# A change to a kernel

A Trainium2 kernel in Tile. Each change is traced through the code before it is run; then its result is given, and at the end why.

## The reference

~~~python
import numpy as np
import jax
import jax.numpy as jnp
def _softmax(x, axis=-1):
    return jax.nn.softmax(x, axis=axis)
def _gelu(x):
    return jax.nn.gelu(x, approximate=True)
def _silu(x):
    return jax.nn.silu(x)
def _sigmoid(x):
    return jax.nn.sigmoid(x)
def _layernorm(x, axis=-1, eps=1e-05):
    m = jnp.mean(x, axis=axis, keepdims=True)
    v = jnp.var(x, axis=axis, keepdims=True)
    return (x - m) / jnp.sqrt(v + eps)
def _scatter_add(tgt, idx, src, axis=0):
    return tgt.at[idx].add(src)
def _segment_sum(src, seg, n):
    return jax.ops.segment_sum(src, seg, n)
kernel_name = 'mk_gnn_preln_d1_gnn_r8_1a4c0d'
def setup_inputs(seed: int=0):
    np.random.seed(seed)
    _w = jnp.asarray
    def _rec_inputs():
        import jax
        import jax.numpy as jnp
        _gk = jax.random.key(seed)
        x = -0.0005121 + 1.001 * jax.random.normal(jax.random.fold_in(_gk, 1), (6250, 64), jnp.float32)
        _s = jax.random.randint(jax.random.fold_in(_gk, 2), (100000,), 0, 6250, jnp.int32)
        _d = jax.random.randint(jax.random.fold_in(_gk, 3), (100000,), 0, 6250, jnp.int32)
        _loop = jnp.arange(6250, dtype=jnp.int32)
        src = jnp.concatenate([_s, _d, _loop])
        dst = jnp.concatenate([_d, _s, _loop])
        _o = jnp.argsort(dst, stable=True)
        src = src[_o]
        dst = dst[_o]
        edge_attr_64 = -8.16379e-05 + 0.999858 * jax.random.normal(jax.random.fold_in(_gk, 12), (206250, 64), jnp.float32)
        return (x, src, dst, edge_attr_64)
    x, src, dst, edge_attr_64 = _rec_inputs()
    def _L0_gnn_setup():
        import jax, jax.numpy as jnp
        import numpy as np
        N_NODES = 6250
        N_EDGES = 200000
        HID = 64
        key = jax.random.key(seed)
        ks = jax.random.split(key, 8)
        node_feat = jax.random.normal(ks[0], (N_NODES, HID), dtype=jnp.float32)
        edge_feat = jax.random.normal(ks[1], (N_EDGES, HID), dtype=jnp.float32)
        src = jax.random.randint(ks[2], (N_EDGES,), 0, N_NODES, dtype=jnp.int32)
        dst = jax.random.randint(ks[3], (N_EDGES,), 0, N_NODES, dtype=jnp.int32)
        s1 = 1.0 / np.sqrt(HID)
        s2 = 1.0 / np.sqrt(2 * HID)
        W1 = jax.random.uniform(ks[4], (HID, 2 * HID), jnp.float32, -s1, s1)
        b1 = jax.random.uniform(ks[5], (2 * HID,), jnp.float32, -s1, s1)
        W2 = jax.random.uniform(ks[6], (2 * HID, HID), jnp.float32, -s2, s2)
        b2 = jax.random.uniform(ks[7], (HID,), jnp.float32, -s2, s2)
        return {'node_feat': node_feat, 'edge_feat': edge_feat, 'src': src, 'dst': dst, 'W1': W1, 'b1': b1, 'W2': W2, 'b2': b2}
    _L0_gnn_all = _L0_gnn_setup()
    _L0_gnn_in = {k: v for k, v in _L0_gnn_all.items() if k in ('W1', 'b1', 'W2', 'b2')}
    del _L0_gnn_all
    return {'x': x, 'src': src, 'dst': dst, 'edge_attr_64': edge_attr_64, 'L0_gnn_W1': _L0_gnn_in['W1'], 'L0_gnn_b1': _L0_gnn_in['b1'], 'L0_gnn_W2': _L0_gnn_in['W2'], 'L0_gnn_b2': _L0_gnn_in['b2']}
def reference(x, src, dst, edge_attr_64, L0_gnn_W1, L0_gnn_b1, L0_gnn_W2, L0_gnn_b2):
    import jax
    import jax.numpy as jnp
    def _L0_gnn_ref(node_feat, edge_feat, src, dst, W1, b1, W2, b2):
        import jax, jax.numpy as jnp
        import numpy as np
        N_NODES = 6250
        N_EDGES = 200000
        HID = 64
        msg = node_feat[src] + edge_feat
        agg = jax.ops.segment_sum(msg, dst, num_segments=node_feat.shape[0])
        h = jax.nn.relu(agg @ W1 + b1)
        return h @ W2 + b2
    h = jnp.maximum(_layernorm(x, axis=-1), 0.0)
    x = x + _L0_gnn_ref(h, edge_attr_64, src, dst, L0_gnn_W1, L0_gnn_b1, L0_gnn_W2, L0_gnn_b2)
    return x
_drawn_inputs = setup_inputs
def setup_inputs(seed=0):
    import zlib
    import numpy as np
    out = dict(_drawn_inputs(seed))
    spreads = {}
    factors = {'L0_gnn_b1': 7.07, 'L0_gnn_b2': 3.761}
    for name, (base, spread) in spreads.items():
        noise = np.random.default_rng([zlib.crc32(name.encode()), seed]).standard_normal(out[name].shape)
        drawn = base * np.exp(spread * noise) if base else spread * noise
        out[name] = jnp.asarray(drawn.astype(out[name].dtype))
    for name, factor in factors.items():
        out[name] = (out[name] * factor).astype(out[name].dtype)
    return out
~~~

## The kernel

This version passes the check below. Parts that the changes do not touch are left out, as marked.

~~~python
import struct
from contextlib import ExitStack
import concourse.bass as bass
import concourse.tile as tile
from concourse import mybir
from concourse.bass import ds
from concourse.masks import make_identity
from concourse._compat import with_exitstack
F32 = mybir.dt.float32
BF16 = mybir.dt.bfloat16
I32 = mybir.dt.int32
I16 = mybir.dt.int16
U8 = mybir.dt.uint8
F8 = mybir.dt.float8e5
F32R = mybir.dt.float32r
AF = mybir.ActivationFunctionType
OP = mybir.AluOpType
AX = mybir.AxisListType
PSUM = bass.MemoryType.PSUM
P = 128
N = 6250
E = 206250
D = 64
HID = 128
EPS = 1e-5
NP = 126
J = 8
G = -(-E // (P * J))
GN = 256
GB = 2
W = 42
CN = 42
JQ = 4
JP = 3
CT = JQ * JP
CE = CT * P
CQ = JP * P
QS = (0, 9, 20, 24)
WQ = 18
QP = 32
assert WQ <= QP and JQ * QP == 128 and QS[-1] + WQ == CN
WR = 64
WR_BITS = 6
ACOLS = N + W + WR
GP = 20
GA = G - GP
EA = GA * P * J
JL = 4
assert (E - (G - 1) * P * J) <= P * JL and J % JL == 0
HI = 49
LO_BITS = 7
DST_BITS = 13
V = 3
SLOTS = 127
NX = 14
BT = 84
BN = V * BT
NW = 23
SB = 3
ST = 6
STEPS = BT // ST
FRESH = 8
# ... lines 63 to 77 stand in the diff
LAST_HOT_AT = (2, 5)
TAKE = 0
PLACE = 3
GROUPS = (1, 3)
LAST_GROUPS = (1, 5)
LAYERS = {11: 2}
LAST_LAYERS = {1: 2, 4: 2, 7: 2}
BY_VECTOR = 24
BTL = 56
PAIR = 2 * ST
WPC = 64
TILES = (NW - 1) * BT + BTL
NWIN = TILES - NX
NS = NWIN * V
IC = -(-NWIN // P)
PC = -(-IC // 2)
FAR = 16383
NC = NS // CN
CV = CN // V
assert NC * CN == NS and BN % CN == 0 and CV * V == CN and NX == CV
RC = P // JQ
NT = -(-NC // RC)
L1 = 256
NR = GN * P * J // L1 // P
Q1 = 64
QA = Q1 + P
assert Q1 % 32 == 0 and Q1 + 96 <= GA < QA
DUMP = N + 2
A8 = 8
WS = 4
WL = 2
WE = 4
MARK = 0x4300
DIGIT_BITS = 0x4200
ONE = 0x3c
TOP = 0x60
HOTS = 3
ROWS = 2
EB = 36
# ... lines 117 to 129 stand in the diff
@with_exitstack
def gnn_kernel(ctx: ExitStack, tc: tile.TileContext, x, src_t, dst_t, dst_g, edge, w1, b1, w2, b2, out):
    nc = tc.nc
    start = [b * BN - (NX * V if b > SB else 0) for b in range(NW)] + [NS]
    while start[-1] < N:
        start.append(min(start[-1] + BN, N))
    NB = len(start) - 1
    pairs = [(start[b + 1] - start[b]) // 2 for b in range(NB)]
    assert max(pairs) == NP and 2 * sum(pairs) == N
    def nodes(b):
        return start[b + 1] - start[b]
    def columns_of_block(b):
        return BN if b < NW - 1 else BTL * V
    def block_of(n):
        b = min(n // STEPS, NW - 1)
        return b, n - b * STEPS
    consts = ctx.enter_context(tc.tile_pool(name="consts", bufs=1))
    dram = ctx.enter_context(tc.tile_pool(name="dram", bufs=1, space=bass.MemoryType.DRAM))
    ps = ctx.enter_context(tc.tile_pool(name="ps", bufs=2, space=PSUM))
    work = ctx.enter_context(tc.tile_pool(name="work", bufs=2))
    small = ctx.enter_context(tc.tile_pool(name="small", bufs=1))
    table = dram.tile([HI * P, D], F32, name="table")
    packed = dram.tile([QA * P * J, 1], I32, name="packed")
    packed_1 = dram.tile([(Q1 + 1) * P * J, 1], I32, name="packed_1")
    agg = consts.tile([P, ACOLS], F32, name="sums")
    h2 = consts.tile([P, HI, 2 * D], F32R, name="h2")
    kq = consts.tile([P, 2, R, 2, 2], BF16, name="kq")
    kv = consts.tile([P, R, 2, 2], BF16, name="kv")
    hotb = consts.tile([P, HOTS, HT, (WS + WL) * A8], I32, name="hotb")
    late = ctx.enter_context(tc.tile_pool(name="late", bufs=1))
    pools = [tc.tile_pool(name=n, bufs=1, reuse_waits="tile") for n in ("lists", "other")]
    pr = pools[0].__enter__()
    order = tc.manual_schedule()
    order.__enter__()
    firsts_i = pr.tile([P, NR], I32, name="firsts_i")
    nc.sync.dma_start(firsts_i.unsqueeze(2), dst_g.rearrange("q h (r k) -> q (h r) k", k=L1)[:, :, 0:1])
    src = pr.tile([P, GA * J], I32, name="src")
    dstn = pr.tile([P, 2, P * J], I32, name="dstn")
    dst_rows = dst_g.rearrange("q h k -> (q h) k")
    nc.scalar.dma_start(src[:, :Q1 * J], src_t[:, :Q1 * J])
    nc.sync.dma_start(dstn[:Q1 + 1, 0], dst_rows[:Q1 + 1])
    firstp_i = pr.tile([1, GP + GA % 2], I32, name="firstp_i")
    nc.scalar.dma_start(firstp_i.rearrange("o (q h k) -> o q h k", h=2, k=1),
                        dst_g[GA // 2:G // 2, :, 0:1].unsqueeze(0))
    xl = consts.tile([P, HI, D], F32, tag="x", name="xl")
    nc.gpsimd.memset(xl[:, HI - 1, :], 0.0)
    thirds = [(0, 16), (16, 32), (32, HI)]
    def load_x(k, queue):
        h0, h1 = thirds[k]
        h1 = min(h1, HI - 1)
        queue.dma_start(xl[:, h0:h1, :], x[h0 * P:h1 * P, :].rearrange("(h l) d -> l h d", l=P))
    nc.sync.dma_start(xl[:N % P, HI - 1, :], x[N - N % P:, :])
    load_x(0, nc.sync)
    load_x(1, nc.sync)
    zero = small.tile([P, 1], F32, name="zero")
    nc.vector.memset(zero, 0.0)
    starts = small.tile([1, NT * RC], F32, name="starts")
    nc.vector.memset(starts, 0.0)
    ones = consts.tile([P, P], F32, name="ones")
    nc.vector.memset(ones, 1.0)
    onesb = small.tile([P, P], BF16, name="onesb")
    nc.vector.memset(onesb, 1.0)
    minus = pr.tile([P, P], BF16, name="minus")
    nc.vector.memset(minus, -1.0)
    root = small.tile([P, 1], F32, name="root")
    nc.scalar.activation(root, zero, AF.Sqrt)
    srcl = pr.tile([P, 2, P, J], I32, name="srcl")
    for part, z in ((srcl[Q1:Q1 + 32, 0], zero[Q1:Q1 + 32]), (srcl[96:, 1], zero[96:])):
        nc.scalar.activation(part.rearrange("q p j -> q (p j)"), z.to_broadcast([32, P * J]), AF.Copy,
                             bias=float(FAR << DST_BITS))
    HW = V * P
    iota_hw = pr.tile([P, IC + 1], F32, name="iota_hw")
    nc.gpsimd.iota(iota_hw, pattern=[[HW, IC + 1]], base=0, channel_multiplier=0,
                   allow_small_or_imprecise_dtypes=True)
    iota_v = pr.tile([P, P], F32, name="iota_v")
    nc.gpsimd.iota(iota_v, pattern=[[V, P]], base=-HW, channel_multiplier=0,
                   allow_small_or_imprecise_dtypes=True)
    nfirst = small.tile([P, IC], F32, name="nfirst")
    nc.gpsimd.iota(nfirst, pattern=[[HW, IC]], base=0, channel_multiplier=V,
                   allow_small_or_imprecise_dtypes=True)
# ... lines 210 to 223 left out
    for k, of in enumerate((1.0 - W, 0.5, WQ - 0.5)):
# ... lines 225 to 287 left out
    def gather(rows, source, index, op=OP.bypass):
# ... lines 289 to 300 left out
    def seek(i0, n):
        for i in range(i0, i0 + n):
            nc.scalar.activation(agg[:, junk_at:junk_at + L1 // 2].bitcast(BF16), rows_of[i], AF.Sign,
                                 bias=nhalf[:, i:i + 1], accum_out=first[:, i, 1:2])
    def place(i0, n):
        to = first[:, i0:i0 + n, 0]
        nc.vector.scalar_tensor_tensor(to, first[:, i0:i0 + n, 1], -0.5, middle[:, i0:i0 + n],
                                       op0=OP.mult, op1=OP.add)
        nc.vector.tensor_tensor(first_i[:, i0:i0 + n], to, limit[:, i0:i0 + n], op=OP.min)
# ... lines 310 to 365 left out
    def chunk_turn(t):
        relq = known.pop(("n", t)).rearrange("r (p k) -> r k p", k=JP)
        pt = ps.tile([P, JP, P], F32, tag="po", name="pdst", bufs=1)
        for k in range(JP):
            nc.tensor.transpose(pt[:, k, :], relq[:, k, :], ident)
        nc.scalar.activation(rel[:, t * RC:(t + 1) * RC].rearrange("p c q k -> p (c q) k"),
                             pt.rearrange("p k r -> p r k"), AF.Copy)
# ... lines 373 to 425 left out
        runs = [(0, own, BN), (own, BN, own)]
# ... lines 427 to 498 left out
    def norm_h(k):
        h0, h1 = thirds[k]
        nc.vector.scalar_tensor_tensor(xh[:, h0:h1], xh[:, h0:h1], 0.0, wide(rs, h0, h1), op0=OP.max, op1=OP.mult)
        nc.sync.dma_start(table.rearrange("(l h) d -> l h d", l=P)[:, h0:h1, :], xh[:, h0:h1])
# ... lines 503 to 554 left out
    seek(0, 2)
    norm_var(0)
    place(0, 2)
    norm_center(2)
    norm_var(1)
    seek(2, 2)
# ... lines 561 to 563 left out
    seek(4, 3)
# ... lines 565 to 578 left out
        part, of = slice(e * P * JL // J, (e + 1) * P * JL // J), slice((G - 1) * J + e * JL, (G - 1) * J + (e + 1) * JL)
# ... lines 580 to 707 left out
        of = fl[:, 2:4, :].rearrange("p a i -> p i a")
# ... lines 709 to 717 left out
        pick, of, one = flags["pick"], flags["of"], flags["one"]
# ... lines 719 to 775 left out
        of = work.tile([P, EB, 2, WE], BF16, name="of", bufs=1)
# ... lines 777 to 789 left out
        at, of = codes[j * HT // EB]
# ... lines 791 to 807 left out
        of = pc.bitcast(U8).rearrange("p (m h k) -> p h m k", h=WPC, k=4)
# ... lines 809 to 822 left out
    after = consts.tile([P, HI * D], F32, tag="x", name="after")
# ... lines 824 to 904 left out
        slot, b0 = next((slot, b0) for b0, b1, slot in kept if b0 <= bs[0] and bs[-1] < b1)
        return xs[slot][:pairs[bs[0]], bs[0] - b0:bs[-1] + 1 - b0]
    def mlp_add(bs):
        po = outs.pop(bs)
        for of, i in alike(bs):
            y = rows_of_x(of)
            nc.vector.tensor_tensor(y, po[:pairs[of[0]], i:i + len(of)], y, op=OP.add)
    def mlp_store(bs):
        stored.update(bs)
        for of, _ in alike(bs):
            nc.sync.dma_start(out[start[of[0]]:start[of[-1] + 1], :].rearrange("(b p k) d -> p b k d", b=len(of), k=2),
                              rows_of_x(of))
    parts_of = {}
    rows_of_h = {}
    def load_h(g):
        parts_of[g] = work.tile([P, J, D], F32, name="pfeat", bufs=ROWS)
        n = tiles_of(g)
        rows = edge[g * P * J:g * P * J + P * n, :].rearrange("(p e j) d -> e p (j d)", e=J // n, j=n)
        for e in range(J // n):
            nc.sync.dma_start(parts_of[g][e * P * n // J:(e + 1) * P * n // J, :n].rearrange("p j d -> p (j d)"),
                              rows[e])
    queue = []
    pool = [0.0]
    def fetch_h(g):
        if g >= G:
            return
        rows_of_h[g] = work.tile([P, J, D], F32, name="hrows", bufs=ROWS)
        for j in range(tiles_of(g)):
            queue.append((GATHER_US, lambda j=j: gather(
                rows_of_h[g][:, j, :], table[:, :], src_p[:, (g - GA) * J + j:(g - GA) * J + j + 1])))
        queue.append((0.0, lambda: fetched.setdefault(g, pool[0])))
    fetched = {}
    left = [1e9]
    def pool_until(us):
        while queue and pool[0] <= us and (left[0] > 0 or queue[0][0] == 0.0):
            cost, f = queue.pop(0)
            pool[0] += cost
            left[0] -= cost > 0.0
            f()
    def open_gathers(b):
        nc.gpsimd.tensor_copy(root[0:1], by_node[b][0:1, 0:1])
        left[0] = QUIET_GATHERS
        pool[0] = max(pool[0], clock((b + 1) * STEPS) + LAND_US)
    def add_rows(g):
        n = tiles_of(g)
        to = parts_of[g][:, :n]
        nc.vector.tensor_tensor(to, to, rows_of_h.pop(g)[:, :n], op=OP.add)
        fetch_h(g + ROWS)
    def features_h(g):
        read_bases(g, 1)
        sum_group(g, parts_of.pop(g))
        if g + ROWS < G:
            load_h(g + ROWS)
    fetch_pair(0)
    for g in range(GA, GA + 2):
        load_h(g)
    for i in range(7, IC):
        fetch_row(i)
    norm_scale()
    for f in unpack_pair(0):
        f()
    turn(0, P, columns(0))
    place(2, 5)
    src_merge(1)
    everything = packed.rearrange("(q k) o -> q (k o)", k=P * J)
    nc.sync.dma_start(everything[Q1:], dstn[:, 1])
    nc.sync.dma_start(everything[:Q1], dstn[:Q1, 0])
    chunk_starts(0, 2 * RC, "pc", 2)
    encode(0)
    rows_of_tiles(0)
    chunk_rows(0, 2 * RC)
    chunk_quarters(0, 2)
    chunk_numbers()
    pools[0].__exit__(None, None, None)
    ring = ctx.enter_context(pools[1]).tile([P, HI, (STEPS + FRESH) * SC], F32R, name="ring")
    def first_loads():
        src_hi = late.tile([P, GP * J], I32, tag="part", name="src_hi")
        table_rows(src_p, src_hi)
        load(0)
    before = {
# ... lines 985 to 999 stand in the diff
        90: [lambda: chunk_quarters(2, NT)],
        93: [lambda: chunk_columns(2, NT)],
        95: [lambda: chunk_index(2, NT)],
        100: [lambda: outside(0), lambda: outside(1)],
        (NW - 1) * STEPS + 8: [limits],
        (NW - 1) * STEPS + 9: [limits_found],
    }
    for k, n in enumerate(CLEARS):
        before.setdefault(n, []).append(lambda k=k: clear(k, len(CLEARS)))
    for n in range(2 * RP):
        before.setdefault(106 + 14 * n, []).append(lambda n=n: inside_rel(n))
    for k in range(3):
        before.setdefault(SPLITS[k], []).append(lambda k=k: split_upper(k))
        before.setdefault(SPLITS[k] + 1, []).append(lambda k=k: split_lower(k))
    for n, f in zip(SECOND, (second_ends, second_flags, second_ranks, second_picks, second_words, second_found, second_fetch)):
        before.setdefault(n, []).append(f)
    def deadline(c):
        return c // EB * EB // ST - EB // ST + AHEAD - 1
    turns = {}
    tops = {}
    def encoded(n):
        return ((n - AHEAD) * ST // EB + 2) * EB
    def unpack_later(n, f):
        fs = []
        before.setdefault(n, []).append(lambda: fs.extend(f()))
        for k in range(4):
            before.setdefault(n + k, []).append(lambda k=k: fs[k]())
    def turn_later(n, i, p, cols):
        for k, f in TURN:
            (turns if f in "kv" else tops).setdefault(n + k, []).append(
                {"k": lambda: turn_keys(i, p), "v": lambda: turn_values(i, p), "0": lambda: key_copies(i, 0, cols),
                 "1": lambda: key_copies(i, 1, cols), "p": lambda: value_powers(i, cols)}[f])
    for i in range(1, IC):
        c0, c1 = columns(i)[0][2], columns(i)[-1][2] + columns(i)[-1][1] - columns(i)[-1][0]
        n = min((n for n in range(deadline(c0) + 1 - TURN[-1][0]) if n % STEPS in (TURNS if i > 2 else (6,) if i < 2 else (2,)) and c1 - R <= encoded(n)),
                key=lambda n: (i > 2 and TURNS.index(n % STEPS), -n))
        if i > 1 and i % 2 == 0:
            k = 9 if i > 2 else 4
            before.setdefault(max(n - k - 16, 3), []).append(lambda i=i: i > 2 and queue.insert(
                0, (WORDS_US * 2, lambda: fetch_pair(i))))
            unpack_later(n - k, lambda i=i: unpack_pair(i))
        assert n <= (NW - 1) * STEPS + 7
        turn_later(n, i, P, columns(i))
    n = 37
    assert n + TURN[-1][0] <= deadline(SX)
    unpack_later(n - 4, lambda: unpack(2 * PC, 1, NX, second_b, NX, after[:, :3 * 2 * 2 * P // 2].bitcast(I16)
                                       .rearrange("p (a b c s) -> p a b c s", a=3, b=2, c=2)))
    turn_later(n, 2 * PC, NX, [(0, NX, SX)])
    for t in range(1, NT):
        n = 78 + 14 * t
        before.setdefault(n, []).append(lambda t=t: t > 1 and queue.insert(0, (GATHER_US, lambda: fetch_dst(t))))
        n = 48 if t == 1 else 87 + 14 * t
        before.setdefault(n, []).append(lambda t=t: chunk_nodes(t))
        before.setdefault(n + 2 + (t > 1), []).append(lambda t=t: chunk_turn(t))
    def clock(n):
        return n * HEAD_US if n < STEPS else STEPS * HEAD_US + (n - STEPS) * STEP_US
    for g in range(len(kept)):
        n = 50 + 4 * g if g < 2 else 94 if kept[g][2] == 2 else XB * g * STEPS + 10
        before.setdefault(n, []).append(lambda g=g: residual(g))
        before.setdefault(min(n + 12, NSTEP - 1), []).append(lambda g=g: add_b2(g))
    ready = []
    queued = set()
    layer_of = {}
    for m in range(NB):
        layer_of[m] = (m // 2 * 2, m // 2 * 2 + 1) if m < NW - 3 else (m,)
    made_ready = set()
    def now_ready(m, first=False):
        made_ready.add(m)
        bs = layer_of[m]
        if all(b in made_ready for b in bs):
            ready.insert(len([x for x in ready if first and x[0] < bs[0]]) if first else len(ready), bs)
    later = {}
    def at_step(step, f, *a):
        later.setdefault(step, []).append(lambda: f(*a))
    def mlp(m, n, late):
        for k, f in zip((0, late, late + 1, late + 2), (mlp_hidden, mlp_product, mlp_add, mlp_store)):
            at_step(n + k, f, m)
    for b in range(NW):
        n = b * STEPS
        for u, at_c, at_h in zip(of_block[b], FIRST_CHUNKS if b == 0 else CHUNKS if b < NW - 1 else LAST_CHUNKS,
                                 FIRST_HOT_AT if b == 0 else HOT_AT if b < NW - 1 else LAST_HOT_AT):
            at_step(n + at_h, chunk_hot, u)
            for c in range(units[u][2]):
                at_step(n + at_c[c], chunk_sum, u, c)
        if b < NW - 1:
            at_step(n + STEPS + (TAKE if b else FIRST_TAKE), take_sums, b)
            at_step(n + STEPS + (TAKE if b else FIRST_TAKE), open_gathers, b)
            for u in of_block[b]:
                at_step(n + STEPS + (PLACE if b else FIRST_PLACE), chunk_place, u)
    h_next = added = GA
    def add_later(n):
        upto = h_next
        def f():
            add_sums()
            for m in range(NW, NB):
                if min(start[m + 1] + 30, N) * (E / N) <= upto * P * J and m not in queued:
                    queued.add(m)
                    now_ready(m)
        at_step(n, f)
    assert len(PART) == FRESH + 1
    for n in range(NSTEP):
        b, s = block_of(n)
        for f in tops.get(n, []) + before.get(n, []):
            f()
        if n % 2:
            count(n)
        if n % (HT // ST) == 0:
            rows_of_tiles(n // (HT // ST) + 1)
        if n % (EB // ST) == AHEAD and n // (EB // ST) * EB + EB < TILES:
            encode(n // (EB // ST) + 1)
        if b and 1 <= s < FRESH:
            products(b - 1, PART[s], PART[s + 1])
        if b and s == FRESH:
            add_products(b - 1)
            if b - 1 > SB:
                now_ready(b - 1)
        if n in SECONDS:
            k = SECONDS.index(n)
            add_seconds(2 * k)
            if 2 * k + 2 >= NX:
                for m in range(SB + 1):
                    now_ready(m, True)
        of = LAYERS if b < NW - 1 else LAST_LAYERS
        if s in of and ready:
            mlp(ready.pop(0), n, of[s])
# ... lines 1125 to 1131 stand in the diff
                group_hot(h_next)
                at_step(n + 2, features_h, h_next)
                h_next += 1
                add_later(n + 5)
            if n == 3:
                pool[0] = clock(n - 1) + OPENING_US
            pool_until(clock(n) + LAND_US)
    left[0] = 1e9
    pool_until(2 * NSTEP * STEP_US)
    for n in sorted(later):
        for f in later[n]:
            f()
    add_sums()
    b = NW - 1
    take_sums(b)
    early = [m for m in ready if m[0] < NW]
    late_layers = sorted((m,) for m in range(NW, NB) if m not in queued or (m,) in ready)
    rest = range(h_next, G)
    for g in rest[:GB]:
        group_hot(g)
    for g in range(added, min(h_next + ROWS, G)):
        add_rows(g)
        pool_until(1e9)
    def last_group(g):
        add_sums()
        if g >= h_next + GB:
            group_hot(g)
        features_h(g)
        if g + ROWS < G:
            add_rows(g + ROWS)
            pool_until(1e9)
    done = [0]
    slot = {}
    def fill(n):
        z = min(done[0] + n, HI)
        if z > done[0]:
            products(b, done[0], z)
        done[0] = z
    def hidden(m):
        slot[m] = len(slot) % 3
        mlp_hidden(m, slot[m])
    def output(m):
        mlp_product(m, slot[m])
        mlp_add(m)
        mlp_store(m)
    def layers_of(ms):
        for m, ahead in zip(ms, [None] + ms):
            if ahead is not None:
                fill(4)
            hidden(m)
            if ahead is not None:
                output(ahead)
        if ms:
            fill(6)
            output(ms[-1])
    fill(6)
    if early:
        hidden(early[0])
        fill(6)
    for u in of_block[b]:
        chunk_place(u)
    if early:
        output(early[0])
    layers_of(early[1:])
    for g in rest:
        fill(2)
        last_group(g)
    if rest:
        fill(8)
    add_sums()
    layers_of(late_layers)
    fill(HI)
    add_products(b)
    hidden((b,))
    output((b,))
    for g in range(GA, G):
        assert done_at[g] <= 31 * (g - GA) + NEED_P, (g, done_at[g], 31 * (g - GA) + NEED_P)
    order.__exit__(None, None, None)
    odd = nc.values_load(odd_i, min_val=0, max_val=4)
    with tc.If(odd > 0):
# ... lines 1212 to 1303 left out
~~~

## The check

Each version is built for the chip and then run in the instruction-level simulator with its race detector on. The run must end, and the outputs must be finite and agree with the reference within bounds. A version can fail by a data race, a semaphore race, a deadlock, NaN or inf, wrong values, a read of memory that it has not written, or a refusal by the build. The simulator fills memory that was never written with NaN and refuses most reads of bytes that still belong to an earlier tile. Tile gives a tile its slot at its first write; tiles of one tag take their slots in the order in which the code first writes them, while other ready work may be reordered; a deadlock over slots is found when the kernel is built.

## Change 1, to the kernel above

~~~diff
--- before.py
+++ after.py
@@ -63,15 +63,16 @@
 SC = ST * V
 TURNS = (13, 8, 3)
 TURN = ((0, "k"), (1, "0"), (2, "1"), (2, "v"), (3, "p"))
-SPLITS = (8, 12, 15)
-CLEARS = (61, 47, 33, 19, 17)
-SECOND = (19, 20, 21, 22, 23, 24, 24)
+SPLITS = (8, 14, 16)
+CLEARS = (61, 47, 41, 33, 29)
+SECOND = (23, 24, 25, 26, 27, 28, 28)
 PART = (0, 0, 12, 12, 24, 24, 36, 36, HI)
 CHUNKS = ((9, 9), (11, 11), (13, 13))
 FEATS = 6
 FIRST_CHUNKS = ((13, 13), (15, 15), (16, 16))
 FIRST_HOT_AT = (9, 11, 14)
-FIRST_TAKE = 3
+FIRST_ADD = 23
+FIRST_TAKE = 5
 FIRST_PLACE = 6
 LAST_CHUNKS = ((4, 4), (8, 8))
 HOT_AT = (3, 6, 10)
@@ -117,13 +118,13 @@
 HT = 18
 R = 7 * EB
 assert EB % HT == 0 and HT % ST == 0 and 32 * WS == P and 32 * WL >= HI and STEPS % 2 == 0 and FRESH % 2 == 0
-HEAD_US = 1.7
+HEAD_US = 1.4
 STEP_US = 1.04
 GATHER_US = 1.3
 WORDS_US = 1.7
 LAND_US = 4.0
 NEED_P = N - 31 * GP - 6
-OPENING_US = 8.0
+OPENING_US = 9.0
 QUIET_GATHERS = 8
 def four_bytes(byte):
     return struct.unpack("<f", bytes([byte] * 4))[0]
@@ -985,15 +986,16 @@
         1: [lambda: norm_h(0)],
         2: [lambda: chunk_columns(0, 2), lambda: chunk_index(0, 2), lambda: fetch_dst(0), lambda: fetch_dst(1),
             lambda: fetch_pair(2), lambda: [fetch_h(g) for g in range(GA, GA + ROWS)]],
-        3: [first_loads, lambda: norm_h(1), lambda: norm_h(2)],
+        3: [first_loads],
+        6: [lambda: chunk_turn(0), lambda: norm_h(1)],
+        7: [lambda: norm_h(2)],
         4: [lambda: load(1)],
         5: [lambda: load(2), lambda: chunk_nodes(0)],
-        6: [lambda: chunk_turn(0)],
-        10: [lambda: seek(7, 2)],
-        12: [lambda: seek(9, 2)],
-        14: [lambda: seek(11, 2)],
-        16: [lambda: seek(13, IC - 13)],
-        18: [lambda: place(7, IC - 7)],
+        12: [lambda: seek(7, 2)],
+        15: [lambda: seek(9, 2)],
+        18: [lambda: seek(11, 2)],
+        20: [lambda: seek(13, IC - 13)],
+        22: [lambda: place(7, IC - 7)],
         13: [find_groups],
         87: [lambda: chunk_starts(2 * RC, NC)],
         89: [lambda: chunk_rows(2 * RC, NC)],
@@ -1125,7 +1127,7 @@
         for f in later.pop(n, []) + turns.pop(n, []):
             f()
         if n >= 3:
-            if added in parts_of and fetched.get(added, 1e9) + LAND_US <= clock(n):
+            if n >= FIRST_ADD and added in parts_of and fetched.get(added, 1e9) + LAND_US <= clock(n):
                 add_rows(added)
                 added += 1
             if s in (GROUPS if b < NW - 1 else LAST_GROUPS) and h_next < added:
~~~

### Trace

1. The hunks, in order.
- Constants: SPLITS, CLEARS and SECOND move to later steps. FIRST_ADD = 23 is new. FIRST_TAKE goes from 3 to 5.
- Cost model: HEAD_US goes from 1.7 to 1.4 and OPENING_US from 8.0 to 9.0. These decide at which step queued Pool gathers are written into the program.
- `before`: `norm_h(1)` moves from step 3 to 6 and `norm_h(2)` from 3 to 7. Both write DRAM tile `table` from `xh`. `chunk_turn(0)` (PSUM tag "po") stays at 6. The seeks move from 10/12/14/16 to 12/15/18/20 and `place(7, ...)` from 18 to 22.
- Main loop: `add_rows` also requires `n >= FIRST_ADD` (tag "hrows", `parts_of`).

2. Order of the dict. Keys 6 and 7 now stand before 4 and 5, but the loop looks up `before.get(n, [])`, so key order has no effect. Each key still appears once: 12 replaces 10, and 13 keeps `find_groups`. Later `setdefault(...).append` calls extend these lists. This closes.

3. FIRST_TAKE = 5. `take_sums(0)` and `open_gathers(0)` go to step 14 + 5 = 19, and `chunk_place` to 14 + 6 = 20. The last sums of block 0 are at step 16. `products(0, PART[s], PART[s+1])` runs for s = 1..7. PART[1]..PART[2] is 0..12 at s = 1, which is step 15, and `at_step` items at 16 come after that. The same order held before the change, so the only new part is take at 19 against place at 20. Take still precedes place. The body of `take_sums` is left out, so nothing more can be read from it.

4. Seeks and place. `seek(7,2)` at 12, `seek(9,2)` at 15, `seek(11,2)` at 18 and `seek(13,2)` at 20 cover first[:, 7:15, 1], with IC = ceil(1890/128) = 15. `place(7, 8)` at 22 reads columns 7..14 after all four. SECOND then begins at 23, after place. The readers of `first` in SECOND come at 23 or later, so that order holds on the printed lines. SPLITS at (8, 14, 16) put upper parts at 8, 14, 16 and lower parts at 9, 15, 17. Their bodies are left out.

5. Who writes `table`? `norm_h(k)` ends with `nc.sync.dma_start(table.rearrange("(l h) d -> l h d", l=P)[:, h0:h1, :], xh[:, h0:h1])`. Row r has h = r mod 49. Third 0 covers h 0..15, third 1 covers 16..31, and third 2 covers 32..48. Only norm_h(2) writes the rows with r mod 49 >= 32, which is 17 of every 49 rows.

6. Who reads `table`, and when? `fetch_h(g)` at step 2 only appends lambdas to `queue`: `gather(rows_of_h[g][:, j, :], table[:, :], src_p[...])`, each with cost GATHER_US = 1.3. `pool_until` writes them into the program. Question: can one come out before step 7?
At n = 3 the loop sets `pool[0] = clock(n - 1) + OPENING_US` = 2 * 1.4 + 9.0 = 11.8. `pool_until(clock(n) + LAND_US)` has these limits:
- n = 3: 4.2 + 4 = 8.2, nothing.
- n = 4: 5.6 + 4 = 9.6, nothing.
- n = 5: 7.0 + 4 = 11.0, nothing.
- n = 6: 8.4 + 4 = 12.4. Since 11.8 <= 12.4 and left[0] = 1e9, one item is popped and pool[0] becomes 13.1, so the loop stops.
- n = 7: 9.8 + 4 = 13.8. One more item is popped, after `before[7]`.
Before the change, pool[0] = 3.4 + 8.0 = 11.4 and the limits were 9.1, 10.8 and 12.5. The first gather came at n = 5, after all norm_h calls at 1 and 3.

7. Could another item be first in the queue at n = 6 and push the gather back? `queue.insert(0, ...)` appears for fetch_pair(i) with even i > 2 and for fetch_dst(t) with t > 1. The latter starts at step 78 + 28 = 106. For i = 4, the turn step must satisfy c1 - R <= encoded(n), with R = 252. If columns of i = 4 end near 5 * 128 = 640, encoded(n) must reach about 388, so (n - AHEAD) is about 53 or more. The insertion at n - 25 is then past step 25. It is not at step 3. The printed lines show no other insertion, so the head item is the gather of g = GA = 182, j = 0.

8. Order at n = 6. `before[6]` runs first, so norm_h(1) is written, and pool_until at the end of the same trip writes gather 0. norm_h(2) is written at the start of trip 7. The dependency tracker works from traced order, so the gather waits for the table writes of thirds 0 and 1. The DMA of third 2 is a later write over a tile already read, so it is held behind the gather. That rules out a race and fixes the wrong order. `manual_schedule` keeps the written order on each engine as well.

9. Do the indices hit the missing third? Column 0 of `src_p` for group 182 holds 128 source nodes of real edges, since E - 181 * 1024 leaves plenty. They are random over 6250, mapped to table rows. About 17/49 of 128, near 44 rows, have h in 32..48. Those bytes of the DRAM tile `table` have no earlier writer in the printed lines. The body of `gather` is left out, but it receives `table[:, :]` and cannot supply those rows.

10. What follows: the fetched rows land in `hrows` for g = 182. `add_rows(182)` from step 23 adds them to `pfeat`, and `features_h` sums them. FIRST_ADD only delays this use; it does not refetch. The unwritten bytes are NaN in the simulator, so NaN would follow at that add even if the read itself were let through.

11. FIRST_ADD and hrows. ROWS = 2, so groups 182 and 183 hold both slots until the adds at 23 onwards. Each add pops its rows before `fetch_h(g + ROWS)` queues the next, and those first writes come after the add in program order. No cycle over slots results. QUIET_GATHERS = 8 opens at step 19, which limits how many gathers are issued.

12. Weighing. The moved seeks, place and add gate close on their printed order. The fault is the gather written at step 6 ahead of norm_h(2) at step 7, which is certain because both positions are fixed by trace-time arithmetic. The forecast is a read of rows of `table` that nothing has written yet, with NaN as its visible consequence if it surfaces only downstream.

Verdict before the run: it reads memory that it has not written, or goes out of bounds (chance of passing: 4 in 100).

### Result

The version produced NaN or inf.

~~~text
NonfiniteError: table_69 has 2816 nan elements, 34.375% of the runs that the gather moves
~~~

## Trying a fix

Steps 6, 8 and 9 found it: 2816 NaNs are 44 whole rows of 64, the estimate for the missing third, and 34.375% of 128 * 64. The repair must write `norm_h(2)` before step 6's `pool_until`; raising `OPENING_US` instead would shift every queued gather.

~~~diff
--- before.py
+++ after.py
@@ -988,6 +988,5 @@
             lambda: fetch_pair(2), lambda: [fetch_h(g) for g in range(GA, GA + ROWS)]],
         3: [first_loads],
-        6: [lambda: chunk_turn(0), lambda: norm_h(1)],
-        7: [lambda: norm_h(2)],
+        6: [lambda: chunk_turn(0), lambda: norm_h(1), lambda: norm_h(2)],
         4: [lambda: load(1)],
         5: [lambda: load(2), lambda: chunk_nodes(0)],
~~~

`before[6]` is written ahead of `pool_until` in the same trip, so all three thirds of `table` precede the first gather, which then waits for them. `norm_h(2)` stood at step 3 in the passing kernel, so its inputs are ready at 6; no tile or slot is added. The remaining risk is a second fault, hidden by the early stop, in the moved seeks, clears, splits or `take_sums`, whose bodies are partly left out. Chance of passing: 85 in 100.

The patched version passed the check.

The run confirms that `norm_h(2)`, written in trip 6 ahead of `pool_until`, cures the fault; the patched version was not run on a chip. It gives up only the separate step 7 for that call. `OPENING_US` was another place, but "shift every queued gather" is too strong: `pool[0] = max(pool[0], ...)` in `open_gathers` absorbs the shift wherever its floor binds. The other hunks passed together; none was tested alone.

## Why change 1 failed

The rule is that a gather sees only writes traced before it, and, by the text of the check, unwritten memory is NaN in the simulator. In the first kernel all three `norm_h` calls stood at steps 1 and 3, ahead of the first gather. A run on a chip would be harmed too, by the code: those rows would hold whatever DRAM held, and the sums would take it.

The trace in hindsight. The forecast of a failure and its cause were right; the verdict named a read of unwritten memory, and the result is filed as NaN or inf. Steps 5, 6 and 9 decided it. The result settles the doubt of step 7, whether another item stood first in the queue, and the patched version bears out the order that step 8 describes.

Step 7 is loose in "about 53 or more": encoded(n) >= 388 needs 11 * 36 = 396, so (n - AHEAD) * 6 >= 324 and n - AHEAD >= 54; the finding is unchanged. Its "near 640" rests on the left-out `columns`, so "certain" in step 12 was too strong before the run. Step 4 on the readers of `first`, step 8 on `manual_schedule`, and step 9 on `gather` rest on left-out lines or guesses. Step 9 also subtracts 181 * 1024 where group 182 begins at edge 182 * 1024; enough edges remain, so its finding stands. Step 3 is wrong that take against place is "the only new part": `take_sums(0)` at 19 now also follows `products(0, 24, 36)` of trip 19, which it preceded when it stood at 17; the passing run showed no fault there. No second fault was named, and the passing run showed none.

To carry over. When a change moves producers to later steps or alters a time constant that decides where queued gathers are written out, compute the first trip that emits a gather and confirm that every write of its source that it must see stands in an earlier trip, or earlier in the same one.
